# A change to a kernel

A Trainium2 kernel in raw Bass. Each change is traced through the code before it is run; then its result is given, and at the end why.

## The kernel

This version passes the check below. Parts that the changes do not touch are left out, as marked.

~~~python
import math
from contextlib import ExitStack
import numpy as np
import concourse.bass as bass
from concourse import mybir
IMG, PATCH, CH = 224, 16, 12
SIDE = IMG // PATCH
HALF = PATCH // 2
GRP = 4
NG = CH // GRP
XP = GRP * SIDE * 2
XF = HALF * IMG
D = 192
HEADS, HD = 12, 16
PAIRS = HEADS // 2
TXT = 32
T = SIDE * SIDE + TXT
TT = T // 2
IMG1 = SIDE * SIDE - TT
C = D // 2
C1 = C + 1
E, TOPK, HID = 8, 2, 512
NEG = -1e30
FAR = 1 << 20
RW = 204
COL_W, COL_ID = D, D + E
LN_EPS, RMS_EPS = 1e-5, 1e-6
SUB = 4
ROWS = TT * SUB
def capacity(tokens):
    return int(math.ceil(1.25 * TOPK * tokens / E))
# ... lines 32 to 58 left out
    filler = np.zeros((TT, 2, 2, RW), np.uint32)
    for par in range(2):
# ... lines 61 to 77 left out
CONST_NAMES = ["cos", "sin", "ident", "mask_q0", "mask_q1", "mask_k", "sel", "split", "small",
               "before", "patch", "filler"]
class Batch:
    def __init__(self, half, par, lag=0):
        self.par = (par - lag) % 2
        self.half = half + (par - lag) // 2
        self.b = 2 * half + (par - lag)
    def ago(self, n):
        return Batch(self.half, self.par, n)
def wait(eng, sem, value):
    if not (isinstance(value, int) and value <= 0):
        eng.wait_ge(sem, value)
def hold(eng, sem, value, held):
    if not (isinstance(value, int) and value <= 0):
        eng.wait_ge(sem, value)
        eng.sem_inc(held, 1)
def build(nc, x, txt, chan_w, norm_scale, norm_bias, w_attn, b_attn, w_proj, b_proj, sinks,
          rezero, gate_t, w13_t, w2_t, norm_w_t, const, out):
    fp32, fp32r, bf16 = mybir.dt.float32, mybir.dt.float32r, mybir.dt.bfloat16
    u32 = mybir.dt.uint32
    ALU, ACT, AX = mybir.AluOpType, mybir.ActivationFunctionType, mybir.AxisListType
    B = x.shape[0]
    TOKENS = B * T
    CAP = capacity(TOKENS)
    SLOTS = E * CAP
    FILLS = CAP // T
    TILES = CAP // ROWS
    assert FILLS * T == CAP and TILES * ROWS == CAP and TILES % 2 == 0 and B % 2 == 0
    assert CAP % (2 * T) == 0
    moe_rows = nc.dram_tensor("moe_rows", [SLOTS + ROWS, RW], fp32).ap()
    ctx = ExitStack()
    with ctx:
        def sb(name, shape, dt=fp32):
            return ctx.enter_context(nc.sbuf_tensor(name, shape, dt))
        def sem(name):
            return ctx.enter_context(nc.semaphore(name))
        bank = [ctx.enter_context(nc.psum_tensor(f"bank{i}", [128, 512], fp32)) for i in range(8)]
# ... lines 115 to 125 left out
        before = sb("before", [TT, TT], bf16)
        ones = sb("ones", [TT, TT], bf16)
        patch = sb("patch", [XP, SIDE])
        filler = sb("filler", [TT, 2, 2, RW], u32)
# ... lines 130 to 197 left out
        taken = 0
        def view(parts, a, b):
            nonlocal taken
            taken += a * b
            assert taken <= 2 * NG * XF
            return arena[0:parts, taken - a * b:taken].rearrange("p (a b) -> p a b", a=a)
        w_raw = view(128, 2, 2 * HID)
        xr = [view(TT, SUB, RW) for _ in range(2)]
        z = view(TT, SUB, 256)
        act_g = view(128, 2, ROWS)
        hid = view(128, 4, ROWS)
        y = view(TT, SUB, D)
        ys = [view(TT, SUB, D) for _ in range(2)]
        nw = sb("nw", [128, 2])
        w_hi = [sb(f"w_hi{i}", [128, 2, 2 * HID], fp32r) for i in range(2)]
        w_lo = [sb(f"w_lo{i}", [128, 2, 2 * HID], fp32r) for i in range(2)]
        w_dn = [prob[:, 4 * D * i:4 * D * (i + 1)].rearrange("p (j n) -> p j n", j=4) for i in range(2)]
        sq = prob[0:TT, 8 * D:(8 + SUB) * D].rearrange("p (s n) -> p s n", s=SUB)
        ssum = sb("ssum", [TT, SUB])
        rms = sb("rms", [TT, SUB])
        rms2 = sb("rms2", [TT, SUB])
        za_hi = sb("za_hi", [128, ROWS], fp32r)
        za_lo = sb("za_lo", [128, ROWS], fp32r)
        zb_hi = sb("zb_hi", [128, ROWS], fp32r)
        zb = sb("zb", [128, ROWS], fp32r)
        w_slot = sb("w_slot", [TT, SUB])
        who = [sb(f"who{i}", [TT, SUB], u32) for i in range(2)]
        loaded = sem("loaded")
        staged = sem("staged")
        unstaged = sem("unstaged")
        cleared = sem("cleared")
        prepared = sem("prepared")
# ... lines 230 to 232 left out
        held = sem("held")
# ... lines 234 to 239 left out
        spare_set = sem("spare_set")
# ... lines 241 to 276 left out
        w_loaded = sem("w_loaded")
        w_rounded = sem("w_rounded")
        w_split = sem("w_split")
        rows_loaded = [sem(f"rows_loaded{i}") for i in range(2)]
        squared, rms_sum, rms_made, z_scaled, z_made = (sem(n) for n in ("squared", "rms_sum", "rms_made", "z_scaled", "z_made"))
        za_turned, zb_turned = sem("za_turned"), sem("zb_turned")
        za_rounded, zb_rounded = sem("za_rounded"), sem("zb_rounded")
        za_split, zb_split = sem("za_split"), sem("zb_split")
        gate_up = [sem(f"gate_up{j}") for j in range(4)]
        silued = sem("silued")
        hid_made = [sem(f"hid_made{j}") for j in range(4)]
        down = sem("down")
        y_added, y_weighted = sem("y_added"), sem("y_weighted")
        added = [sem(f"added{i}") for i in range(2)]
        N_SMALL = 21
        MASKS = 5
        def setup_sync(sp):
            for dst, src in (
                (cos[:, :, :], const["cos"]), (sin[:, :, :], const["sin"]), (ident[:, :], const["ident"]),
# ... lines 296 to 304 left out
            ):
                with nc.allow_non_contiguous_dma(reason="columns of a few vectors"):
                    sp.dma_start(dst, src).then_inc(loaded, 16)
            for g in range(NG):
                sp.dma_start(chan[:, g, :], chan_w[GRP * g:GRP * (g + 1), :].unsqueeze(1)
                             .to_broadcast([GRP, SIDE * 2, D])).then_inc(loaded, 16)
            sp.wait_ge(cleared, 1)
            sp.dma_start(w_out[0:C, :, :], w_proj.rearrange("(c p) n -> p c n", p=C)).then_inc(loaded, 16)
# ... lines 313 to 316 left out
            for n, (name, parts, width) in enumerate((("mask_q0", TT, 4 * TT), ("mask_q1", TT, 2 * T),
# ... lines 318 to 321 left out
                if len(src.shape) == 3:
                    src = src.rearrange("p a b -> p (a b)")
                sp.dma_start(staging[0:parts, 0:width], src).then_inc(staged, 16)
            sp.wait_ge(loaded, 16 * N_SMALL)
            sp.dma_start(out[TOKENS:TOKENS + ROWS, :].rearrange("(p s) n -> p s n", s=SUB),
                         filler[:, 0, 0, 0:D].bitcast(fp32).unsqueeze(1).to_broadcast([TT, SUB, D])
                         ).then_inc(spare_set, 16)
            sp.dma_start(moe_rows[SLOTS:SLOTS + ROWS, :].rearrange("(a p s) n -> p a (s n)", p=TT, s=2),
                         filler[:, 0:ROWS // T, :, :].bitcast(fp32).rearrange("p a s n -> p a (s n)")
                         ).then_inc(spare_set, 16)
            sp.wait_ge(folded, 1)
            sp.dma_start(w_qkv[C:C1, 1, :], b_fold[:, :]).then_inc(bias_placed, 16)
        x_img = x.rearrange("b (g c) (q r) w -> b (c q) g (r w)", g=NG, r=HALF)
        out_b = out[0:TOKENS, :].rearrange("(b t p) n -> b p t n", t=2, p=TT)
        rows_e = moe_rows[0:SLOTS, :].rearrange("(e f p s) n -> f p e (s n)", e=E, p=TT, s=2)
        def load_image(sp, at):
            wait(sp, x_pooled, NG * (at.b - 1))
            sp.dma_start(xin[at.par][:, :, :], x_img[at.b, :, :, :]).then_inc(x_loaded[at.par], 16)
        def load_text(sp, at):
            wait(sp, ln1_done, at.b - 1)
            wait(sp, h_kept, at.b - 1)
            sp.dma_start(h[at.par][IMG1:TT, 1, :], txt[at.b, :, :]).then_inc(txt_loaded[at.par], 16)
        def fill_slots(sp, at):
            wait(sp, filled[at.par], 16 * at.half)
            sp.dma_start(rows_e[at.b, :, :, :],
                         filler[:, at.par, :, :].bitcast(fp32).rearrange("p s n -> p (s n)")
                         .unsqueeze(1).to_broadcast([TT, E, 2 * RW])).then_inc(filled[at.par], 16)
        def store_h2(sp, at):
            sp.wait_ge(h2_made, at.b + 1)
            sp.dma_start(out_b[at.b, :, :, :], h2[at.par][:, :, :]).then_inc(h2_stored[at.par], 16)
        def setup_vector(dve):
            n = 0
            def done(ins):
                nonlocal n
                n += 1
                ins.then_inc(step0, 1)
            nc.vector.memset(sink_key[:, :], 0.0)
            nc.vector.memset(minus_half[:, :], -0.5)
            nc.vector.memset(w_out[:, :, :], 0.0).then_inc(cleared, 1)
            for tile in (w_qkv[C:C1, :, :], k_t[:, :, :, :].bitcast(fp32), q_t[:, :, :].bitcast(fp32),
                         shift[:, :, :], seen[:, :], val[0][:, :, :, :], val[1][:, :, :, :], row[0][:, :, :],
                         row[1][:, :, :]):
                nc.vector.memset(tile, 0.0)
            done(nc.vector.memset(ones[:, :], 1.0))
            dve.wait_ge(step0, n)
            for tile in (xn[:, :, :, C:C1], yn[:, :, :, C:C1], shift[:, :, 2 * HEADS:2 * HEADS + 2],
                         val[0][:, :, :, HD:HD + 1], val[1][:, :, :, HD:HD + 1]):
                nc.vector.memset(tile, 1.0)
            dve.wait_ge(loaded, 16 * N_SMALL)
            for k, (dst, parts, width) in enumerate((
                    (mask_q0[:, :, :], TT, 4 * TT), (mask_q1[:, :, :], TT, 2 * T), (mask_k[:, :, :], TT, 4 * TT),
                    (sel[:, :, :], 128, HEADS * (TT + 1)), (before[:, :], TT, TT))):
                dve.wait_ge(staged, 16 * (k + 1))
                src = staging[0:parts, 0:width]
                if len(dst.shape) == 3:
                    src = src.rearrange("p (a b) -> p a b", a=dst.shape[1])
                nc.vector.tensor_copy(dst, src).then_inc(unstaged, 1)
            nc.vector.tensor_copy(ident_r[:, :], ident[:, :])
            nc.vector.tensor_scalar(sink_tok[:, :], sink_tok[:, :], 4.0, None, ALU.mult)
            done(nc.vector.tensor_scalar(sink_ones[:, :], sink_key[:, :], 4.0, None, ALU.mult))
            nc.vector.tensor_copy(token[:, :], small[0:TT, 2 * E:2 * E + 2])
            dve.wait_ge(step0, n)
            done(nc.vector.tensor_copy(sink_hi[:, :], sink_ones[:, :]))
            dve.wait_ge(step0, n)
            done(nc.vector.scalar_tensor_tensor(out=sink_ones[:, :], in0=sink_hi[:, :].bitcast(fp32), scalar=split[:, 3:4],
                                                in1=sink_ones[:, :], op0=ALU.mult, op1=ALU.add))
            dve.wait_ge(step0, n)
            dve.wait_ge(unstaged, 4)
            sink_col = staging[:, 0:HEADS]
            dve.wait_ge(unstaged, 5)
            done(nc.vector.tensor_copy(sink_col, sel[:, :, TT:TT + 1].bitcast(fp32).rearrange("p a b -> p (a b)")))
            dve.wait_ge(step0, n)
            sink_at = sel[:, :, TT:TT + 1].rearrange("p a b -> p (a b)")
            done(nc.vector.tensor_tensor(sink_at, sink_ones[:, :], sink_col, ALU.add))
            dve.wait_ge(fold_done, 1)
            nc.vector.tensor_tensor(b_fold[:, 0:288], bank[0][0:1, 0:288], b_row[:, 0:288], ALU.add)
            nc.vector.tensor_tensor(b_fold[:, 288:576], bank[1][0:1, 0:288], b_row[:, 288:576],
                                    ALU.add).then_inc(folded, 1)
            for c in range(2):
                nc.vector.tensor_scalar(w_qkv[0:C, c, :], w_qkv[0:C, c, :], scale_col[:, c:c + 1], None, ALU.mult)
            nc.vector.tensor_scalar(w_out[:, :, :], w_out[:, :, :], rez[:, 0:1], None,
                                    ALU.mult).then_inc(prepared, 1)
            dve.wait_ge(prepared, 1)
            dve.wait_ge(step0, n)
        def setup_tensor(pe):
            pe.wait_ge(loaded, 16 * N_SMALL)
            for half in range(2):
                for c in range(2):
                    last = nc.tensor.matmul(bank[half][0:1, 0:288], bias_col[:, c:c + 1],
                                            w_qkv[0:C, c, 288 * half:288 * (half + 1)],
                                            start=(c == 0), stop=(c == 1))
            last.then_inc(fold_done, 1)
            pe.wait_ge(prepared, 1)
            pe.wait_ge(bias_placed, 16)
        TURNS = (0, 3, 1, 4, 2, 5)
        def pool_image(dve, at, g):
            if g == 0:
                dve.wait_ge(x_loaded[at.par], 16 * (at.half + 1))
                wait(dve, x_spread, at.b - 1)
            ins = nc.vector.tensor_reduce(
                pooled[at.par][:, g, :], xin[at.par][:, g, :].rearrange("p (r j c) -> p j r c", r=HALF, c=PATCH),
                AX.XY, ALU.add)
            ins.then_inc(x_pooled, 1)
        def norm1_stats(dve, at):
# ... lines 426 to 436 left out
            nc.vector.tensor_scalar(var1[:, :], mv1[:, :, 1:2].rearrange("p a b -> p (a b)"), LN_EPS, None,
                                    ALU.add).then_inc(ln1_step, 1)
        def norm1_apply(dve, at):
            n = at.b + 1
            dve.wait_ge(ln1_step, 4 * n)
            wait(dve, xn_turned, n - 1)
            for t in range(2):
                ins = nc.vector.tensor_scalar(xn[:, t, :, 0:C], h[at.par][:, t, :].rearrange("p (c k) -> p c k", c=2),
                                              mv1[:, t, 0:1], rstd1[:, t:t + 1], ALU.subtract, ALU.mult)
            ins.then_inc(ln1_done, 1)
        def rotate(dve, at, t):
            n = at.b + 1
            dve.wait_ge(qk_made[t], n)
            wait(dve, qk_rotated[t], 2 * at.b)
            src = bank[6 + t][0:TT, 0:2 * D]
            nc.vector.tensor_tensor(rot_c[:, t, :].rearrange("p (a k) -> p a k", k=8), src.rearrange("p (a k) -> p a k", k=8),
                                    cos[:, t, :].unsqueeze(1).to_broadcast([TT, 48, 8]), ALU.mult)
            nc.vector.tensor_tensor(rot_s[:, t, :].rearrange("p (a k) -> p a k", k=16), src.rearrange("p (a k) -> p a k", k=16),
                                    sin[:, t, :].unsqueeze(1).to_broadcast([TT, 24, 16]), ALU.mult).then_inc(qk_read[t], 1)
        def split_qk(dve, at, r):
            dve.wait_ge(qk_rounded, 6 * at.b + r + 1)
# ... lines 458 to 475 left out
        def max_scores(dve, at, k):
# ... lines 477 to 482 left out
            else:
                kk = k - 3
                dst, src = top[:, 1, 2 * kk:2 * kk + 2], bank[(k + 2) % 4][0:TT, 0:2 * T].rearrange("p (a n) -> p a n", a=2)
            nc.vector.tensor_reduce(dst, src, AX.X, ALU.max).then_inc(maxed[k], 1)
        def make_shift(dve, at):
            n = at.b + 1
# ... lines 489 to 496 left out
        def split_shift(dve, at):
            dve.wait_ge(shift_rounded, at.b + 1)
            nc.vector.scalar_tensor_tensor(out=shift_t[:, :], in0=shift_hi[:, :].bitcast(fp32), scalar=split[:, 2:3],
                                           in1=bank[5][:, 0:T], op0=ALU.mult, op1=ALU.add).then_inc(shift_ready, 1)
        def normalize(dve, at, t):
            n = at.b + 1
            dve.wait_ge(y_turned[t], n)
            src = bank[4 + t][0:TT, 0:3 * 128].rearrange("p (a k) -> p a k", k=32)
            nc.vector.reciprocal(rden[:, t, :], src[:, :, HD:HD + 1].rearrange("p a b -> p (a b)")).then_inc(den_ready, 1)
            dve.wait_ge(den_ready, 2 * at.b + t + 1)
            if t == 0:
# ... lines 508 to 512 left out
        def residual(dve, at):
            n = at.b + 1
            dve.wait_ge(projected, n)
            dve.wait_ge(h_kept, n)
            wait(dve, h2_stored[at.par], 16 * at.half)
            nc.vector.tensor_tensor(h2[at.par][:, :, :], bank[5][0:TT, 0:2 * D].rearrange("p (t n) -> p t n", t=2),
                                    h_keep[:, :, :], ALU.add).then_inc(h2_made, 1)
        def norm2_stats(dve, at):
            n = at.b + 1
# ... lines 522 to 530 left out
            nc.vector.tensor_scalar(var2[:, :], mv2[:, :, 1:2].rearrange("p a b -> p (a b)"), LN_EPS, None,
                                    ALU.add).then_inc(ln2_step, 1)
        def norm2_apply(dve, at):
            n = at.b + 1
            dve.wait_ge(ln2_step, 4 * n)
            wait(dve, scattered[at.par], 64 * at.half)
            for t in range(2):
                ins = nc.vector.tensor_scalar(row[at.par][:, t, 0:D], h2[at.par][:, t, :], mv2[:, t, 0:1], rstd2[:, t:t + 1],
                                              ALU.subtract, ALU.mult)
            ins.then_inc(ln2_done, 1)
        def choose(dve, at):
# ... lines 542 to 560 left out
            wait(dve, seen_counted, at.b)
            nc.vector.tensor_tensor(hot_sum[:, :, :], hot[:, :, 0, :], hot[:, :, 1, :], ALU.add).then_inc(hots_summed, 1)
        def weigh(dve, at):
            n = at.b + 1
# ... lines 565 to 602 left out
        def spread_patches(pool, at):
            wait(pool, h_summed, at.b)
            for g in range(NG):
                pool.wait_ge(x_pooled, NG * at.b + g + 1)
                ins = nc.gpsimd.tensor_tensor(spread[:, g, :].rearrange("p (i j) -> p i j", j=SIDE),
                                              pooled[at.par][:, g, :].unsqueeze(1).to_broadcast([XP, SIDE, SIDE]),
                                              patch[:, :].unsqueeze(2).to_broadcast([XP, SIDE, SIDE]), ALU.mult)
            ins.then_inc(x_spread, 1)
        def inverse_std(pool, at, var, rstd, ln_step):
            pool.wait_ge(ln_step, 4 * at.b + 3)
            nc.gpsimd.tensor_tensor(rstd[:, :], var[:, :], minus_half[:, 0:2], ALU.pow).then_inc(ln_step, 1)
# ... lines 614 to 624 left out
        def copy_h(act, at):
            n = at.b + 1
            act.wait_ge(h_summed, n)
            wait(act, ln1_done, at.b - 1)
            wait(act, h_kept, at.b - 1)
            nc.scalar.activation(h[at.par][:, 0, :], bank[6][0:TT, 0:D], ACT.Copy)
            nc.scalar.activation(h[at.par][0:IMG1, 1, :], bank[6][0:IMG1, D:2 * D], ACT.Copy).then_inc(h_copied, 1)
        def keep_h(act, at):
            act.wait_ge(h_copied, at.b + 1)
            act.wait_ge(txt_loaded[at.par], 16 * (at.half + 1))
            wait(act, h2_made, at.b)
            nc.scalar.activation(h_keep[:, :, :], h[at.par][:, :, :], ACT.Copy).then_inc(h_kept, 1)
        def copy_xn(act, at):
            act.wait_ge(xn_turned, at.b + 1)
            wait(act, v_made, at.b)
            nc.scalar.activation(xn_t[:, :, :], bank[7][0:C1, 0:2 * T].rearrange("p (c n) -> p c n", c=2),
                                 ACT.Copy).then_inc(xn_ready, 1)
        def copy_v(act, at):
            act.wait_ge(v_made, at.b + 1)
            wait(act, attended[2], at.b - 1)
            nc.scalar.activation(val[at.par][0:TT, :, :, 0:HD].rearrange("p t a k -> p (t a) k"),
                                 bank[6][0:TT, 0:2 * D].rearrange("p (a k) -> p a k", k=HD), ACT.Copy).then_inc(v_ready, 1)
        def round_qk(act, at, r):
            n = at.b + 1
            act.wait_ge(qk_turned[r], n)
            if r >= 2:
                act.wait_ge(qk_split[r - 2], n)
            else:
                wait(act, qk_split[r + 4], at.b)
            nc.scalar.activation(rounded[r % 2][:, :], bank[r % 4][:, 0:4 * TT], ACT.Copy).then_inc(qk_rounded, 1)
        def round_shift(act, at):
            act.wait_ge(shift_turned, at.b + 1)
            wait(act, shift_ready, at.b)
            nc.scalar.activation(shift_hi[:, :], bank[5][:, 0:T], ACT.Copy).then_inc(shift_rounded, 1)
# ... lines 659 to 671 left out
        def copy_y(act, at):
            act.wait_ge(attended[2], at.b + 1)
            wait(act, y_turned[1], at.b)
            nc.scalar.activation(y_t[:, 0:2, :], bank[4][:, 0:2 * T].rearrange("p (a n) -> p a n", a=2), ACT.Copy)
            nc.scalar.activation(y_t[:, 2, :], bank[5][:, 0:T], ACT.Copy).then_inc(y_copied, 1)
        def copy_yn(act, at):
            act.wait_ge(yn_turned, at.b + 1)
            wait(act, projected, at.b)
            nc.scalar.activation(yn_t[:, :, :], bank[4][0:C1, 0:2 * T].rearrange("p (c n) -> p c n", c=2),
                                 ACT.Copy).then_inc(yn_ready, 1)
        def copy_xf(act, at):
            act.wait_ge(xf_turned, at.b + 1)
            wait(act, gated, at.b)
            nc.scalar.activation(xf_t[:, :, :], bank[4][0:C, 0:2 * T].rearrange("p (c n) -> p c n", c=2),
                                 ACT.Copy).then_inc(xf_ready, 1)
        def exp_gap(act, at):
            act.wait_ge(gaps_made, at.b + 1)
            wait(act, weights_made, at.b)
            nc.scalar.activation(gexp[:, :], gap[:, :], ACT.Exp).then_inc(gate_exp, 1)
# ... lines 691 to 700 left out
        def turn_xn(pe, at):
            n = at.b + 1
            pe.wait_ge(ln1_done, n)
            wait(pe, qk_read[1], at.b)
            for c in range(2):
                for t in range(2):
                    ins = nc.tensor.transpose(bank[7][0:C1, T * c + TT * t:T * c + TT * (t + 1)], xn[:, t, c, :], ident[0:TT, 0:TT])
            ins.then_inc(xn_turned, 1)
        def make_qk(pe, at, t):
            n = at.b + 1
            pe.wait_ge(xn_ready, n)
            for c in range(2):
                ins = nc.tensor.matmul(bank[6 + t][0:TT, 0:2 * D], xn_t[:, c, TT * t:TT * (t + 1)], w_qkv[:, c, 0:2 * D],
                                       start=(c == 0), stop=(c == 1))
            ins.then_inc(qk_made[t], 1)
        def make_v(pe, at):
            n = at.b + 1
            pe.wait_ge(qk_read[0], n)
            for t in range(2):
                for c in range(2):
                    ins = nc.tensor.matmul(bank[6][0:TT, D * t:D * (t + 1)], xn_t[:, c, TT * t:TT * (t + 1)],
                                           w_qkv[:, c, 2 * D:3 * D], start=(c == 0), stop=(c == 1))
            ins.then_inc(v_made, 1)
# ... lines 724 to 762 left out
        def turn_shift(pe, at):
            n = at.b + 1
            pe.wait_ge(shift_made, n)
            wait(pe, h2_made, at.b)
            for t in range(2):
                ins = nc.tensor.transpose(bank[5][:, TT * t:TT * (t + 1)], shift[:, t, :], ident[0:TT, 0:TT])
            ins.then_inc(shift_turned, 1)
# ... lines 770 to 810 left out
        def after(at, n=1):
            return min(at.b + 1 + n, B) if isinstance(at.b, int) else at.b + 1 + n
        def turn_y(pe, at, t):
            n = at.b + 1
            if t == 0:
                pe.wait_ge(y_copied, n)
            for g in range(3):
                ins = nc.tensor.transpose(bank[4 + t][0:TT, 128 * g:128 * (g + 1)], y_t[:, g, TT * t:TT * (t + 1)], ident[:, :])
            ins.then_inc(y_turned[t], 1)
        def turn_yn(pe, at):
            n = at.b + 1
            pe.wait_ge(y_normed, 2 * n)
            for c in range(2):
                for t in range(2):
                    ins = nc.tensor.transpose(bank[4][0:C1, T * c + TT * t:T * c + TT * (t + 1)], yn[:, t, c, :], ident[0:TT, 0:TT])
            ins.then_inc(yn_turned, 1)
        def project(pe, at):
            n = at.b + 1
            pe.wait_ge(yn_ready, n)
            for t in range(2):
                for c in range(2):
                    ins = nc.tensor.matmul(bank[5][0:TT, D * t:D * (t + 1)], yn_t[:, c, TT * t:TT * (t + 1)], w_out[:, c, :],
                                           start=(c == 0), stop=(c == 1))
            ins.then_inc(projected, 1)
        def turn_xf(pe, at):
            n = at.b + 1
            pe.wait_ge(ln2_done, n)
            for c in range(2):
                for t in range(2):
                    ins = nc.tensor.transpose(bank[4][0:C, T * c + TT * t:T * c + TT * (t + 1)], row[at.par][:, t, C * c:C * (c + 1)],
                                              ident[0:TT, 0:TT])
            ins.then_inc(xf_turned, 1)
        def gate_logits(pe, at):
            n = at.b + 1
            pe.wait_ge(xf_ready, n)
            pe.wait_ge(shift_ready, after(at))
            for t in range(2):
                for c in range(2):
                    ins = nc.tensor.matmul(bank[5][0:TT, E * t:E * (t + 1)], xf_t[:, c, TT * t:TT * (t + 1)], gate[:, c, :],
                                           start=(c == 0), stop=(c == 1))
            ins.then_inc(gated, 1)
# ... lines 852 to 1004 left out
        PEEL = 6
        def steps(eng, step):
            def one(half, par, known):
                i = 2 * half + par if known else None
                step(eng, *(Batch(half, par, lag) if not known or 0 <= i - lag < B else None for lag in range(4)))
            for i in range(PEEL):
                one(i // 2, i % 2, True)
            with eng.Fori(PEEL // 2, B // 2) as half:
                one(half, 0, False)
                one(half, 1, False)
            for i in range(B, B + 3):
                one(i // 2, i % 2, True)
        def pass1_sync(sp):
            def one(half, par, fill, known=None):
                p, a, z = (Batch(half, par, lag) if known is None or 0 <= known - lag < B else None for lag in (0, 1, 3))
                if p:
                    load_image(sp, p)
                if a:
                    load_text(sp, a)
                if fill:
                    fill_slots(sp, p)
                if z:
                    store_h2(sp, z)
            for i in range(PEEL):
                one(i // 2, i % 2, i < FILLS, i)
            with sp.Fori(PEEL // 2, FILLS // 2) as half:
                one(half, 0, True)
                one(half, 1, True)
            with sp.Fori(FILLS // 2, B // 2) as half:
                one(half, 0, False)
                one(half, 1, False)
            for i in range(B, B + 3):
                one(i // 2, i % 2, False, i)
# ... lines 1038 to 1061 left out
        def scatter_waits(pool, z, fill):
            if fill or (fill is None and z.b < FILLS):
                pool.wait_ge(filled[z.par], 16 * (z.half + 1))
            else:
                pool.wait_ge(filled[z.par], 16 * (FILLS // 2))
            scatter_rows(pool, z)
        def scatter_rows(pool, at):
            pool.wait_ge(row_whole, at.b + 1)
            hold(pool, routed, at.b + 1, held)
            for t in range(2):
                for k in range(TOPK):
                    nc.gpsimd.indirect_dma_start(
                        out=moe_rows[0:SLOTS, :],
                        out_offset=bass.IndirectOffsetOnAxis(ap=slot[at.par][:, 2 * t + k:2 * t + k + 1], axis=0),
                        in_=row[at.par][:, t, :], in_offset=None, bounds_check=SLOTS - 1, oob_is_err=False,
                    ).then_inc(scattered[at.par], 16)
        rows_n = moe_rows.rearrange("(n p s) w -> n p s w", p=TT, s=SUB)
        def load_expert(sp, e):
            sp.wait_ge(w_split, e) if not isinstance(e, int) or e else None
            if not isinstance(e, int) or e:
                sp.wait_ge(down, TILES * (e - 1)) if not isinstance(e, int) or e > 1 else None
            for dst, src in ((w_raw[:, 0, :], w13_t[e, 0:128, :]), (w_raw[0:64, 1, :], w13_t[e, 128:D, :]),
                             (w_raw[64:128, 1, :], w13_t[e, 128:D, :]),
                             (nw[:, 0:1], norm_w_t[e, 0:128, :]), (nw[0:64, 1:2], norm_w_t[e, 128:D, :]),
                             (nw[64:128, 1:2], norm_w_t[e, 128:D, :])):
                sp.dma_start(dst, src).then_inc(w_loaded, 16)
        def load_down(sp, e, par):
            sp.dma_start(w_dn[par][:, :, :], w2_t[e, :, :].rearrange("(j p) n -> p j n", p=128)).then_inc(w_loaded, 16)
        def load_rows(sp, n, par, pair):
            wait(sp, y_weighted, n - 1)
            wait(sp, z_made, n - 1)
            sp.dma_start(xr[par][:, :, :], rows_n[n, :, :, :]).then_inc(rows_loaded[par], 16)
        def round_expert(act, e, par):
            act.wait_ge(w_loaded, 112 * (e + 1))
            wait(act, down, TILES * (e - 1))
            for c in range(2):
                ins = nc.scalar.activation(w_hi[par][:, c, :], w_raw[:, c, :], ACT.Copy, scale=nw[:, c:c + 1])
            ins.then_inc(w_rounded, 1)
        def split_expert(dve, e, par):
            dve.wait_ge(w_rounded, e + 1)
            for c in range(2):
                ins = nc.vector.scalar_tensor_tensor(out=w_lo[par][:, c, :], in0=w_raw[:, c, :], scalar=nw[:, c:c + 1],
                                                     in1=w_hi[par][:, c, :].bitcast(fp32), op0=ALU.mult, op1=ALU.subtract)
            ins.then_inc(w_split, 1)
        def square_rows(act, n, par, pair):
            act.wait_ge(rows_loaded[par], 16 * (pair + 1))
            wait(act, rms_sum, n)
            for s in range(SUB):
                ins = nc.scalar.activation(sq[:, s, :], xr[par][:, s, 0:D], ACT.Square, accum_out=ssum[:, s:s + 1])
            ins.then_inc(squared, 1)
        def make_z(dve, n, par):
            dve.wait_ge(squared, n + 1)
            nc.vector.tensor_scalar(rms[:, :], ssum[:, :], 1.0 / D, RMS_EPS / 4.0, ALU.mult, ALU.add).then_inc(rms_sum, 1)
            dve.wait_ge(rms_made, n + 1)
            wait(dve, zb_turned, n)
            for s in range(SUB):
                ins = nc.vector.tensor_scalar(z[:, s, 0:D], xr[par][:, s, 0:D], rms2[:, s:s + 1], None, ALU.mult)
            ins.then_inc(z_scaled, 1)
            dve.wait_ge(z_scaled, n + 1)
            nc.vector.tensor_copy(z[:, :, D:256], z[:, :, 128:D]).then_inc(z_made, 1)
        def turn_z(pe, n):
            pe.wait_ge(z_made, n + 1)
            wait(pe, za_split, n)
            wait(pe, zb_split, n)
            for s in range(SUB):
                ins = nc.tensor.transpose(bank[4][:, TT * s:TT * (s + 1)], z[:, s, 0:128], ident[0:TT, 0:TT])
            ins.then_inc(za_turned, 1)
            for s in range(SUB):
                ins = nc.tensor.transpose(bank[5][:, TT * s:TT * (s + 1)], z[:, s, 128:256], ident[0:TT, 0:TT])
            ins.then_inc(zb_turned, 1)
        def round_z(act, n):
            act.wait_ge(za_turned, n + 1)
            nc.scalar.activation(za_hi[:, :], bank[4][:, 0:ROWS], ACT.Copy).then_inc(za_rounded, 1)
            act.wait_ge(zb_turned, n + 1)
            nc.scalar.activation(zb_hi[:, :], bank[5][:, 0:ROWS], ACT.Copy).then_inc(zb_rounded, 1)
        def split_z(dve, n):
            dve.wait_ge(za_rounded, n + 1)
            nc.vector.tensor_tensor(za_lo[:, :], bank[4][:, 0:ROWS], za_hi[:, :].bitcast(fp32), ALU.subtract).then_inc(za_split, 1)
            dve.wait_ge(zb_rounded, n + 1)
            nc.vector.tensor_copy(zb[0:64, :], zb_hi[0:64, :].bitcast(fp32))
            nc.vector.tensor_tensor(zb[64:128, :], bank[5][64:128, 0:ROWS], zb_hi[64:128, :].bitcast(fp32),
                                    ALU.subtract).then_inc(zb_split, 1)
        def expert_up(pe, n, e_par, j):
            if j == 0:
                pe.wait_ge(za_split, n + 1)
# ... lines 1147 to 1160 left out
            ins.then_inc(gate_up[j], 1)
        def silu(act, n, j):
            act.wait_ge(gate_up[j], n + 1)
            if j >= 2:
                act.wait_ge(hid_made[j - 2], n + 1)
            else:
                wait(act, hid_made[j + 2], n)
            nc.scalar.activation(act_g[:, j % 2, :], bank[2 * (j % 2)][:, 0:ROWS], ACT.Silu).then_inc(silued, 1)
        def make_hid(dve, n, j):
            dve.wait_ge(silued, 4 * n + j + 1)
            if j == 0:
                wait(dve, down, n)
            nc.vector.tensor_tensor(hid[:, j, :], bank[2 * (j % 2) + 1][:, 0:ROWS], act_g[:, j % 2, :], ALU.mult).then_inc(hid_made[j], 1)
        def expert_down(pe, n, e_par):
            wait(pe, y_added, n)
            for j in range(4):
                pe.wait_ge(hid_made[j], n + 1)
                for s in range(SUB):
                    ins = nc.tensor.matmul(bank[6 + s // 2][0:TT, D * (s % 2):D * (s % 2 + 1)], hid[:, j, TT * s:TT * (s + 1)],
                                           w_dn[e_par][:, j, :], start=(j == 0 and s % 2 == 0), stop=(j == 3),
                                           skip_group_check=True)
            ins.then_inc(down, 1)
        def weigh_rows(dve, n, par, pair, e):
            dve.wait_ge(down, n + 1)
            wait(dve, added[par], 16 * SUB * pair)
            for s in range(0, SUB, 2):
                ins = nc.vector.tensor_tensor(y[:, s:s + 2, :], bank[6 + s // 2][0:TT, 0:2 * D].rearrange("p (s n) -> p s n", s=2),
                                              xr[par][:, s:s + 2, 0:D], ALU.add)
            nc.vector.tensor_copy(w_slot[:, :].unsqueeze(2), xr[par][:, :, bass.ds(COL_W + e, 1)])
            nc.vector.tensor_copy(who[par][:, :].unsqueeze(2), xr[par][:, :, COL_ID:COL_ID + 1].bitcast(u32)).then_inc(y_added, 1)
            dve.wait_ge(y_added, n + 1)
            for s in range(SUB):
                ins = nc.vector.tensor_scalar(ys[par][:, s, :], y[:, s, :], w_slot[:, s:s + 1], None, ALU.mult)
            ins.then_inc(y_weighted, 1)
        def inverse_rms(pool, n):
            pool.wait_ge(rms_sum, n + 1)
            nc.gpsimd.tensor_tensor(rms2[:, :], rms[:, :], minus_half[:, 0:SUB], ALU.pow).then_inc(rms_made, 1)
        def add_rows(pool, n, par, pair):
            pool.wait_ge(y_weighted, n + 1)
            if par:
                hold(pool, added[0], 16 * SUB * (pair + 1), held)
            else:
                hold(pool, added[1], 16 * SUB * pair, held)
            for s in range(SUB):
                nc.gpsimd.indirect_dma_start(
                    out=out[:, :], out_offset=bass.IndirectOffsetOnAxis(ap=who[par][:, s:s + 1], axis=0),
                    in_=ys[par][:, s, :], in_offset=None, bounds_check=TOKENS + ROWS - 1, oob_is_err=True,
                    compute_op=ALU.add).then_inc(added[par], 16)
        PT = TILES // 2
        def over_tiles(eng, tile, between=None):
            def expert(e, e_par):
                def pair_of(k):
                    pair = e * PT + k
                    for par in range(2):
                        tile(2 * pair + par, e, e_par, par, pair)
                pair_of(0)
                if between:
                    between(e + 1, 1 - e_par)
                with eng.Fori(1, PT) as k:
                    pair_of(k)
            expert(0, 0)
            expert(1, 1)
            with eng.Fori(1, E // 2) as e2:
                expert(2 * e2, 0)
                expert(2 * e2 + 1, 1)
        def ahead(n, par, pair):
            return n + 1, 1 - par, pair + par
        block = ctx.enter_context(nc.Block())
        @block.sync
        def _(sp):
            setup_sync(sp)
            pass1_sync(sp)
            sp.wait_ge(x_pooled, NG * B)
            sp.wait_ge(attended[2], B)
            load_expert(sp, 0)
            load_down(sp, 0, 0)
            for par in range(2):
                sp.wait_ge(scattered[par], 64 * (B // 2))
            load_rows(sp, 0, 0, 0)
            def tile(n, e, e_par, par, pair):
                n1, par1, pair1 = ahead(n, par, pair)
                sp.wait_ge(z_made, n)
                sp.wait_ge(y_weighted, n)
                sp.dma_start(xr[par1][:, :, :], rows_n[n1, :, :, :]).then_inc(rows_loaded[par1], 16)
            def between(e, par):
                hold(sp, w_split, e, held)
                hold(sp, down, TILES * (e - 1), held)
                for dst, src in ((w_raw[:, 0, :], w13_t[e, 0:128, :]), (w_raw[0:64, 1, :], w13_t[e, 128:D, :]),
                                 (w_raw[64:128, 1, :], w13_t[e, 128:D, :]),
                                 (nw[:, 0:1], norm_w_t[e, 0:128, :]), (nw[0:64, 1:2], norm_w_t[e, 128:D, :]),
                                 (nw[64:128, 1:2], norm_w_t[e, 128:D, :]),
                                 (w_dn[par][:, :, :], w2_t[e, :, :].rearrange("(j p) n -> p j n", p=128))):
                    sp.dma_start(dst, src).then_inc(w_loaded, 16)
            over_tiles(sp, tile, between)
        @block.gpsimd
        def _(pool):
            pool.wait_ge(prepared, 1)
            pass1_gpsimd(pool)
            for par in range(2):
                pool.wait_ge(h2_stored[par], 16 * (B // 2))
            pool.wait_ge(spare_set, 32)
            inverse_rms(pool, 0)
            def tile(n, e, e_par, par, pair):
                inverse_rms(pool, n + 1)
                add_rows(pool, n, par, pair)
            over_tiles(pool, tile)
            for par in range(2):
                pool.wait_ge(added[par], 16 * SUB * E * PT)
        @block.vector
        def _(dve):
            setup_vector(dve)
            steps(dve, step_vector)
            split_expert(dve, 0, 0)
            make_z(dve, 0, 0)
            split_z(dve, 0)
            def tile(n, e, e_par, par, pair):
                n1, par1, pair1 = ahead(n, par, pair)
                make_hid(dve, n, 0)
                make_hid(dve, n, 1)
                make_z(dve, n1, par1)
                make_hid(dve, n, 2)
                make_hid(dve, n, 3)
                split_z(dve, n1)
                weigh_rows(dve, n, par, pair, e)
            over_tiles(dve, tile, lambda e, par: split_expert(dve, e, par))
        @block.scalar
        def _(act):
            act.wait_ge(prepared, 1)
            steps(act, step_scalar)
            round_expert(act, 0, 0)
            square_rows(act, 0, 0, 0)
            round_z(act, 0)
            def tile(n, e, e_par, par, pair):
                n1, par1, pair1 = ahead(n, par, pair)
                silu(act, n, 0)
                silu(act, n, 1)
                square_rows(act, n1, par1, pair1)
                silu(act, n, 2)
                silu(act, n, 3)
                round_z(act, n1)
            over_tiles(act, tile, lambda e, par: round_expert(act, e, par))
        @block.tensor
        def _(pe):
            setup_tensor(pe)
            steps(pe, step_tensor)
            pe.wait_ge(w_split, 1)
            turn_z(pe, 0)
            def tile(n, e, e_par, par, pair):
                if par == 0:
                    pe.wait_ge(w_split, e + 1)
                for j in range(4):
                    expert_up(pe, n, e_par, j)
                turn_z(pe, n + 1)
                expert_down(pe, n, e_par)
            over_tiles(pe, tile)
def kernel(**inputs):
    import concourse.bacc as bacc
    from concourse.bass_utils import run_bass_kernel_spmd
    def host(name):
        return np.asarray(inputs[name])
# ... lines 1321 to 1339 left out
    for name, a in list(arrays.items()) + [("const_" + k, v) for k, v in fixed.items()]:
        a = np.ascontiguousarray(a)
        feeds[f"in_{name}"] = a
        aps[name] = nc.dram_tensor(f"in_{name}", a.shape, mybir.dt.from_np(a.dtype), kind="ExternalInput").ap()
    out = nc.dram_tensor("out", [tokens + ROWS, D], mybir.dt.float32, kind="ExternalOutput").ap()
# ... lines 1345 to 1348 left out
~~~

## The check

Each version is built for the chip and then run in the instruction-level simulator with its race detector on. The run must end, and the outputs must be finite and agree with the reference within bounds. A version can fail by a data race, a semaphore race, a deadlock, NaN or inf, wrong values, a read of memory that it has not written, or a refusal by the build. The simulator fills memory that was never written with NaN and refuses most reads of bytes that still belong to an earlier tile.

## Change 1, to the kernel above

~~~diff
--- before.py
+++ after.py
@@ -104,7 +104,7 @@
     TILES = CAP // ROWS
     assert FILLS * T == CAP and TILES * ROWS == CAP and TILES % 2 == 0 and B % 2 == 0
     assert CAP % (2 * T) == 0
-    moe_rows = nc.dram_tensor("moe_rows", [SLOTS + ROWS, RW], fp32).ap()
+    moe_rows = nc.dram_tensor("moe_rows", [SLOTS + 2 * ROWS, RW], fp32).ap()
     ctx = ExitStack()
     with ctx:
         def sb(name, shape, dt=fp32):
@@ -206,7 +206,7 @@
         z = view(TT, SUB, 256)
         act_g = view(128, 2, ROWS)
         hid = view(128, 4, ROWS)
-        y = view(TT, SUB, D)
+        xw = view(TT, SUB, D)
         ys = [view(TT, SUB, D) for _ in range(2)]
         nw = sb("nw", [128, 2])
         w_hi = [sb(f"w_hi{i}", [128, 2, 2 * HID], fp32r) for i in range(2)]
@@ -220,7 +220,7 @@
         za_lo = sb("za_lo", [128, ROWS], fp32r)
         zb_hi = sb("zb_hi", [128, ROWS], fp32r)
         zb = sb("zb", [128, ROWS], fp32r)
-        w_slot = sb("w_slot", [TT, SUB])
+        w_slot = [sb(f"w_slot{i}", [TT, SUB]) for i in range(2)]
         who = [sb(f"who{i}", [TT, SUB], u32) for i in range(2)]
         loaded = sem("loaded")
         staged = sem("staged")
@@ -286,7 +286,7 @@
         silued = sem("silued")
         hid_made = [sem(f"hid_made{j}") for j in range(4)]
         down = sem("down")
-        y_added, y_weighted = sem("y_added"), sem("y_weighted")
+        numbered, x_weighted, y_weighted = sem("numbered"), sem("x_weighted"), sem("y_weighted")
         added = [sem(f"added{i}") for i in range(2)]
         N_SMALL = 21
         MASKS = 5
@@ -326,9 +326,9 @@
             sp.dma_start(out[TOKENS:TOKENS + ROWS, :].rearrange("(p s) n -> p s n", s=SUB),
                          filler[:, 0, 0, 0:D].bitcast(fp32).unsqueeze(1).to_broadcast([TT, SUB, D])
                          ).then_inc(spare_set, 16)
-            sp.dma_start(moe_rows[SLOTS:SLOTS + ROWS, :].rearrange("(a p s) n -> p a (s n)", p=TT, s=2),
-                         filler[:, 0:ROWS // T, :, :].bitcast(fp32).rearrange("p a s n -> p a (s n)")
-                         ).then_inc(spare_set, 16)
+            sp.dma_start(moe_rows[SLOTS:SLOTS + 2 * ROWS, :].rearrange("(a p s) n -> p a (s n)", p=TT, s=2),
+                         filler[:, 0, :, :].bitcast(fp32).rearrange("p s n -> p (s n)").unsqueeze(1)
+                         .to_broadcast([TT, 2 * ROWS // T, 2 * RW])).then_inc(spare_set, 16)
             sp.wait_ge(folded, 1)
             sp.dma_start(w_qkv[C:C1, 1, :], b_fold[:, :]).then_inc(bias_placed, 16)
         x_img = x.rearrange("b (g c) (q r) w -> b (c q) g (r w)", g=NG, r=HALF)
@@ -1076,20 +1076,14 @@
                         in_=row[at.par][:, t, :], in_offset=None, bounds_check=SLOTS - 1, oob_is_err=False,
                     ).then_inc(scattered[at.par], 16)
         rows_n = moe_rows.rearrange("(n p s) w -> n p s w", p=TT, s=SUB)
-        def load_expert(sp, e):
-            sp.wait_ge(w_split, e) if not isinstance(e, int) or e else None
-            if not isinstance(e, int) or e:
-                sp.wait_ge(down, TILES * (e - 1)) if not isinstance(e, int) or e > 1 else None
+        def load_expert(sp, e, par):
             for dst, src in ((w_raw[:, 0, :], w13_t[e, 0:128, :]), (w_raw[0:64, 1, :], w13_t[e, 128:D, :]),
                              (w_raw[64:128, 1, :], w13_t[e, 128:D, :]),
                              (nw[:, 0:1], norm_w_t[e, 0:128, :]), (nw[0:64, 1:2], norm_w_t[e, 128:D, :]),
-                             (nw[64:128, 1:2], norm_w_t[e, 128:D, :])):
+                             (nw[64:128, 1:2], norm_w_t[e, 128:D, :]),
+                             (w_dn[par][:, :, :], w2_t[e, :, :].rearrange("(j p) n -> p j n", p=128))):
                 sp.dma_start(dst, src).then_inc(w_loaded, 16)
-        def load_down(sp, e, par):
-            sp.dma_start(w_dn[par][:, :, :], w2_t[e, :, :].rearrange("(j p) n -> p j n", p=128)).then_inc(w_loaded, 16)
-        def load_rows(sp, n, par, pair):
-            wait(sp, y_weighted, n - 1)
-            wait(sp, z_made, n - 1)
+        def load_rows(sp, n, par):
             sp.dma_start(xr[par][:, :, :], rows_n[n, :, :, :]).then_inc(rows_loaded[par], 16)
         def round_expert(act, e, par):
             act.wait_ge(w_loaded, 112 * (e + 1))
@@ -1110,8 +1104,6 @@
                 ins = nc.scalar.activation(sq[:, s, :], xr[par][:, s, 0:D], ACT.Square, accum_out=ssum[:, s:s + 1])
             ins.then_inc(squared, 1)
         def make_z(dve, n, par):
-            dve.wait_ge(squared, n + 1)
-            nc.vector.tensor_scalar(rms[:, :], ssum[:, :], 1.0 / D, RMS_EPS / 4.0, ALU.mult, ALU.add).then_inc(rms_sum, 1)
             dve.wait_ge(rms_made, n + 1)
             wait(dve, zb_turned, n)
             for s in range(SUB):
@@ -1119,6 +1111,22 @@
             ins.then_inc(z_scaled, 1)
             dve.wait_ge(z_scaled, n + 1)
             nc.vector.tensor_copy(z[:, :, D:256], z[:, :, 128:D]).then_inc(z_made, 1)
+        def mean_square(dve, n, par, e):
+            dve.wait_ge(squared, n + 1)
+            hold(dve, y_weighted, n - 1, held)
+            nc.vector.tensor_copy(w_slot[par][:, :].unsqueeze(2), xr[par][:, :, bass.ds(COL_W + e, 1)])
+            nc.vector.tensor_scalar(rms[:, :], ssum[:, :], 1.0 / D, RMS_EPS / 4.0, ALU.mult, ALU.add).then_inc(rms_sum, 1)
+        def take_numbers(dve, n, par, pair):
+            dve.wait_ge(rows_loaded[par], 16 * (pair + 1))
+            wait(dve, added[par], 16 * SUB * pair)
+            nc.vector.tensor_copy(who[par][:, :].unsqueeze(2),
+                                  xr[par][:, :, COL_ID:COL_ID + 1].bitcast(u32)).then_inc(numbered, 1)
+        def weigh_x(act, n, par):
+            act.wait_ge(rms_sum, n + 1)
+            wait(act, y_weighted, n)
+            for s in range(SUB):
+                ins = nc.scalar.activation(xw[:, s, :], xr[par][:, s, 0:D], ACT.Copy, scale=w_slot[par][:, s:s + 1])
+            ins.then_inc(x_weighted, 1)
         def turn_z(pe, n):
             pe.wait_ge(z_made, n + 1)
             wait(pe, za_split, n)
@@ -1172,7 +1180,7 @@
                 wait(dve, down, n)
             nc.vector.tensor_tensor(hid[:, j, :], bank[2 * (j % 2) + 1][:, 0:ROWS], act_g[:, j % 2, :], ALU.mult).then_inc(hid_made[j], 1)
         def expert_down(pe, n, e_par):
-            wait(pe, y_added, n)
+            wait(pe, y_weighted, n)
             for j in range(4):
                 pe.wait_ge(hid_made[j], n + 1)
                 for s in range(SUB):
@@ -1180,23 +1188,20 @@
                                            w_dn[e_par][:, j, :], start=(j == 0 and s % 2 == 0), stop=(j == 3),
                                            skip_group_check=True)
             ins.then_inc(down, 1)
-        def weigh_rows(dve, n, par, pair, e):
+        def weigh_rows(dve, n, par):
             dve.wait_ge(down, n + 1)
-            wait(dve, added[par], 16 * SUB * pair)
-            for s in range(0, SUB, 2):
-                ins = nc.vector.tensor_tensor(y[:, s:s + 2, :], bank[6 + s // 2][0:TT, 0:2 * D].rearrange("p (s n) -> p s n", s=2),
-                                              xr[par][:, s:s + 2, 0:D], ALU.add)
-            nc.vector.tensor_copy(w_slot[:, :].unsqueeze(2), xr[par][:, :, bass.ds(COL_W + e, 1)])
-            nc.vector.tensor_copy(who[par][:, :].unsqueeze(2), xr[par][:, :, COL_ID:COL_ID + 1].bitcast(u32)).then_inc(y_added, 1)
-            dve.wait_ge(y_added, n + 1)
+            dve.wait_ge(x_weighted, n + 1)
             for s in range(SUB):
-                ins = nc.vector.tensor_scalar(ys[par][:, s, :], y[:, s, :], w_slot[:, s:s + 1], None, ALU.mult)
+                ins = nc.vector.scalar_tensor_tensor(
+                    out=ys[par][:, s, :], in0=bank[6 + s // 2][0:TT, D * (s % 2):D * (s % 2 + 1)], scalar=w_slot[par][:, s:s + 1],
+                    in1=xw[:, s, :], op0=ALU.mult, op1=ALU.add)
             ins.then_inc(y_weighted, 1)
         def inverse_rms(pool, n):
             pool.wait_ge(rms_sum, n + 1)
             nc.gpsimd.tensor_tensor(rms2[:, :], rms[:, :], minus_half[:, 0:SUB], ALU.pow).then_inc(rms_made, 1)
         def add_rows(pool, n, par, pair):
             pool.wait_ge(y_weighted, n + 1)
+            pool.wait_ge(numbered, n + 1)
             if par:
                 hold(pool, added[0], 16 * SUB * (pair + 1), held)
             else:
@@ -1212,12 +1217,14 @@
                 def pair_of(k):
                     pair = e * PT + k
                     for par in range(2):
-                        tile(2 * pair + par, e, e_par, par, pair)
+                        next_e = e + 1 if par and isinstance(k, int) and k == PT - 1 else e
+                        tile(2 * pair + par, e, e_par, par, pair, next_e)
                 pair_of(0)
                 if between:
                     between(e + 1, 1 - e_par)
-                with eng.Fori(1, PT) as k:
+                with eng.Fori(1, PT - 1) as k:
                     pair_of(k)
+                pair_of(PT - 1)
             expert(0, 0)
             expert(1, 1)
             with eng.Fori(1, E // 2) as e2:
@@ -1232,25 +1239,20 @@
             pass1_sync(sp)
             sp.wait_ge(x_pooled, NG * B)
             sp.wait_ge(attended[2], B)
-            load_expert(sp, 0)
-            load_down(sp, 0, 0)
+            load_expert(sp, 0, 0)
             for par in range(2):
                 sp.wait_ge(scattered[par], 64 * (B // 2))
-            load_rows(sp, 0, 0, 0)
-            def tile(n, e, e_par, par, pair):
-                n1, par1, pair1 = ahead(n, par, pair)
-                sp.wait_ge(z_made, n)
-                sp.wait_ge(y_weighted, n)
-                sp.dma_start(xr[par1][:, :, :], rows_n[n1, :, :, :]).then_inc(rows_loaded[par1], 16)
+            for par in range(2):
+                load_rows(sp, par, par)
+            def tile(n, e, e_par, par, pair, next_e):
+                sp.wait_ge(z_made, n + 1)
+                sp.wait_ge(x_weighted, n + 1)
+                sp.wait_ge(numbered, n + 1)
+                load_rows(sp, n + 2, par)
             def between(e, par):
                 hold(sp, w_split, e, held)
                 hold(sp, down, TILES * (e - 1), held)
-                for dst, src in ((w_raw[:, 0, :], w13_t[e, 0:128, :]), (w_raw[0:64, 1, :], w13_t[e, 128:D, :]),
-                                 (w_raw[64:128, 1, :], w13_t[e, 128:D, :]),
-                                 (nw[:, 0:1], norm_w_t[e, 0:128, :]), (nw[0:64, 1:2], norm_w_t[e, 128:D, :]),
-                                 (nw[64:128, 1:2], norm_w_t[e, 128:D, :]),
-                                 (w_dn[par][:, :, :], w2_t[e, :, :].rearrange("(j p) n -> p j n", p=128))):
-                    sp.dma_start(dst, src).then_inc(w_loaded, 16)
+                load_expert(sp, e, par)
             over_tiles(sp, tile, between)
         @block.gpsimd
         def _(pool):
@@ -1260,7 +1262,7 @@
                 pool.wait_ge(h2_stored[par], 16 * (B // 2))
             pool.wait_ge(spare_set, 32)
             inverse_rms(pool, 0)
-            def tile(n, e, e_par, par, pair):
+            def tile(n, e, e_par, par, pair, next_e):
                 inverse_rms(pool, n + 1)
                 add_rows(pool, n, par, pair)
             over_tiles(pool, tile)
@@ -1270,18 +1272,21 @@
         def _(dve):
             setup_vector(dve)
             steps(dve, step_vector)
+            mean_square(dve, 0, 0, 0)
+            make_z(dve, 0, 0)
             split_expert(dve, 0, 0)
-            make_z(dve, 0, 0)
             split_z(dve, 0)
-            def tile(n, e, e_par, par, pair):
+            take_numbers(dve, 0, 0, 0)
+            def tile(n, e, e_par, par, pair, next_e):
                 n1, par1, pair1 = ahead(n, par, pair)
+                mean_square(dve, n1, par1, next_e)
                 make_hid(dve, n, 0)
-                make_hid(dve, n, 1)
                 make_z(dve, n1, par1)
-                make_hid(dve, n, 2)
-                make_hid(dve, n, 3)
+                for j in range(1, 4):
+                    make_hid(dve, n, j)
                 split_z(dve, n1)
-                weigh_rows(dve, n, par, pair, e)
+                take_numbers(dve, n1, par1, pair1)
+                weigh_rows(dve, n, par)
             over_tiles(dve, tile, lambda e, par: split_expert(dve, e, par))
         @block.scalar
         def _(act):
@@ -1290,13 +1295,13 @@
             round_expert(act, 0, 0)
             square_rows(act, 0, 0, 0)
             round_z(act, 0)
-            def tile(n, e, e_par, par, pair):
+            def tile(n, e, e_par, par, pair, next_e):
                 n1, par1, pair1 = ahead(n, par, pair)
+                square_rows(act, n1, par1, pair1)
                 silu(act, n, 0)
-                silu(act, n, 1)
-                square_rows(act, n1, par1, pair1)
-                silu(act, n, 2)
-                silu(act, n, 3)
+                weigh_x(act, n, par)
+                for j in range(1, 4):
+                    silu(act, n, j)
                 round_z(act, n1)
             over_tiles(act, tile, lambda e, par: round_expert(act, e, par))
         @block.tensor
@@ -1305,7 +1310,7 @@
             steps(pe, step_tensor)
             pe.wait_ge(w_split, 1)
             turn_z(pe, 0)
-            def tile(n, e, e_par, par, pair):
+            def tile(n, e, e_par, par, pair, next_e):
                 if par == 0:
                     pe.wait_ge(w_split, e + 1)
                 for j in range(4):
~~~

### Trace

1. Hunks in diff order.
- `moe_rows` grows to SLOTS + 2*ROWS.
- View `y` becomes `xw`, same size. `w_slot` becomes two tiles.
- `y_added` goes; `numbered` and `x_weighted` come.
- The spare fill covers 2*ROWS rows from `filler[:, 0]` by broadcast.
- `load_expert` takes in the `w_dn` load; `load_rows` loses its waits.
- `make_z` loses its mean part, which goes to `mean_square` with the `w_slot` copy. `take_numbers` and `weigh_x` are new.
- `expert_down` waits `y_weighted`; `weigh_rows` is one fused op per s; `add_rows` also waits `numbered`.
- `over_tiles` peels pair PT-1 and passes `next_e`.
- SP prefetches n+2. DVE and ACT tile orders change. PE and Pool tiles only gain a parameter.

2. Sizes. T = 196+32 = 228, TT = 114, ROWS = 456. CAP = 71.25*B for even divisions, and TILES must be even. B is not printed; B = 64 fits all asserts: CAP 4560, FILLS 20, TILES 10, PT 5, tiles 0..79. The argument uses this example.

3. Do the loads stay in `moe_rows`? The last tile is n = 79, and SP loads n+2 = 81. `rows_n` has 80+2 = 82 entries, so 81 is the last legal index. The fill has a = 912/228 = 4, and the destination is [114, 4, 408]. The source is [114, 408] unsqueezed and broadcast to [114, 4, 408], so the shapes agree and all 912 rows are written.

4. Are rows of tile 80 read before the fill lands? SP itself never waits `spare_set`. Pool does (`pool.wait_ge(spare_set, 32)`) before `inverse_rms(pool, 0)`. The load of 80 is issued after `z_made` >= 79, which follows `rms_made`, which follows Pool's wait. Ordered. Loads 0 and 1 touch expert 0 slots, after both `scattered` waits.

5. Overwrite of `xr[par]` by load n+2. Readers of tile n are:
- `square_rows` and `weigh_x` on ACT;
- the `w_slot` copy, `make_z` and `take_numbers` on DVE.

SP waits `z_made` n+1, `x_weighted` n+1 and `numbered` n+1. The square is behind `squared`, which `mean_square` waits for. The `w_slot` copy precedes the `rms_sum` instruction in the strict FIFO of VectorE, and `weigh_x` and Pool both wait for that count. `weigh_rows` no longer reads `xr`. Closed for n = 0 (values 1, 1, 1), 40 and 79 alike.

6. `rows_loaded[par]` counts. For tile n the waits are 16*(pair+1), by ACT in `square_rows` and DVE in `take_numbers`. The next DMA on that semaphore is load n+2, issued only after `numbered` n+1 and `x_weighted` n+1, so both waits have passed. No two in-flight DMAs share one of these semaphores, which is the hazard the Trainium skill's DMA page describes. Tile 80 needs `rows_loaded[0]` = 656: 41 loads (0, 2, ..., 80), all issued by tile 78. Load 81 has no waiter, but nobody touches `xr[1]` afterwards, and its former readers are done.

7. `w_slot[par]`, written for tile n. Previous readers are `weigh_x(n-2)` and `weigh_rows(n-2)`. `hold(dve, y_weighted, n - 1, held)` covers the second, and the second waited `x_weighted` n-1, covering the first. For n = 0 and 1 the value is <= 0 and skipped with no earlier reader. The new reads come after `rms_sum` n+1 on ACT and, on DVE, after `rms_made` n+1. No visible wait uses `held`.

8. Does `next_e` pick the right column? The `w_slot` of tile n+1 is copied in tile n. With par 0, the next tile is in the same pair: e. With par 1 and k = 0 or symbolic k in 1..PT-2, the next pair is in the same expert: e. With k = PT-1 (an int), par 1: e+1. That is correct at 9->10 and at 19->20, also for symbolic e. At tile 79 it reads column COL_W+8 = COL_ID of tile 80, within RW = 204 (192+8 = 200). That `w_slot` is never consumed.

9. `rms`, `rms2`, `ssum`. `mean_square(n+1)` overwrites `rms` after DVE passed `rms_made` n+1 in `make_z(n)`. Pool writes `rms2` for n+1 after `rms_sum` n+2, which comes after DVE waited `z_scaled` n+1. `square_rows(n+1)` waits `rms_sum` n+1 before touching `ssum`. All close.

10. `who[par]` and `ys[par]`. `take_numbers(n+1)` waits `added[par1]` >= 64*pair1, i.e. the adds of tile n-1 in full. For n+1 = 2: par 0, pair 1, value 64, tile 0's four DMAs. `weigh_rows(n+1)` writes `ys[par1]` later on DVE, so it inherits that wait. `add_rows` reads `who` only after `numbered` n+1. The next increment of that `added` needs `numbered` n+2, after the DVE wait, so the wait cannot be met by other increments. Pool's `hold` pattern still alternates parity.

11. `xw`. Written by ACT after `y_weighted` n (last reader `weigh_rows(n-1)`), read by DVE after `x_weighted` n+1. It lies where `y` lay; the first ACT write follows `rms_sum` 1, which DVE issues after all of pass 1, and SP's loads follow `x_pooled`. The arena sum is unchanged; the extra `w_slot` is 16 bytes of data per partition.

12. Can the new order stall? Tile n, in order:
- ACT `square_rows(n+1)` needs load n+1, issued in SP tile n-1 after `z_made` n, `x_weighted` n, `numbered` n. All belong to earlier DVE/ACT tiles.
- DVE `mean_square(n+1)` needs that square and `y_weighted` n, from tile n-1.
- ACT `silu(0)` needs `expert_up(0)`; `weigh_x(n)` needs only `rms_sum` n+1 and `y_weighted` n.
- DVE `make_z(n+1)` needs Pool `inverse_rms(n+1)`, behind `add_rows(n-1)`, which needs `y_weighted` n, `numbered` n and older adds.
- `make_hid(1)` now follows `make_z`; `silu(3)` and later up steps wait on it, but nothing `make_z` waits for does.
- PE `turn_z(n+1)`, ACT `round_z`, DVE `split_z`, `take_numbers`, then `weigh_rows` behind `down`.

No cycle. Prologue: `make_z(0)` before `split_expert(0)` needs ACT's square and Pool only; PE's `w_split` 1 comes next. Parts of `expert_up` are left out; its operands and `hid_made` order are unchanged.

13. Expert loads. `between` keeps both holds and the same seven DMAs, so 112 per expert holds; it still runs after pair 0. The peeled last pair leaves trip counts 1 + 3 + 1 = 5.

14. PSUM and operands. `expert_down(n)` waits `y_weighted` n, so banks 6 and 7 are read out first. The fused op takes one PSUM input and one SBUF input, both [114, 192], with a [114, 1] fp32 scalar; the Trainium skill's PSUM page limits VectorE to one PSUM tensor input, which is met. `ACT.Copy` with a pointer scale already appears in `round_expert`. w*bank + w*x equals w*(bank + x) up to rounding.

15. Weighing. No fault found. The riskiest access is the deeper prefetch into `xr[par]`; it is closed by the three SP waits at n+1. Residual doubt lies in the unwaited last load and left-out lines. The forecast is a pass.

Verdict before the run: it passes the check (chance of passing: 87 in 100).

### Result

The version failed with a semaphore race.

~~~text
SemaphoreRace: The program ends on core 0 but no engine of the core is ordered after these semaphore increments. Wait for each on core 0 before the program ends (a plain Pool drain also waits for Pool's own DMAs):
  semaphore $225 rows_loaded1: SP (I-641) (incremented it to 656)
~~~

## Trying a fix

The message says that SP raised `rows_loaded1` to 656 and that nothing is ordered after that increment before the program ends. 656 is 16 * 41. Change 1 makes the prologue load tiles 0 and 1, and `load_rows(sp, n + 2, par)` in tiles 0 to 79 load tiles 2 to 81, so each parity gets 41 loads. Parity 0 ends with tile 80, which `square_rows` and `take_numbers` wait for at 656. Parity 1 ends with tile 81, but its last consumer is tile 79, at 640. Step 6 noticed the missing waiter and passed over it. The repair can supply a wait for the 41st parity 1 load. SP, which issues it, can wait once after `over_tiles`, leaving the prefetch as it is.

~~~diff
--- before.py
+++ after.py
@@ -1255,4 +1255,5 @@
                 load_expert(sp, e, par)
             over_tiles(sp, tile, between)
+            sp.wait_ge(rows_loaded[1], 16 * (E * PT + 1))
         @block.gpsimd
         def _(pool):
~~~

The new wait asks for 16 * (8 * 5 + 1) = 656, exactly the final count, so SP is ordered after the load of tile 81. It cannot deadlock, because every load of that parity has been issued before it and no later work depends on SP. Parity 0 already has its waits. The remaining risk is a fault in the reordered tile work that the first message hid, or an effect of left-out lines; a pass is likely. Chance of passing: 90 in 100.

The patched version passed the check.

The pass confirms that load 81 was left open and that the final SP wait for 656 on `rows_loaded[1]` closes it. This is a cure: SP now waits for the transfer itself to land. It gives up no part of the prefetch, since the wait follows the last issue. Parity 0 needs no such line. The patched version was not run on a chip, and the simulator's pass does not show what an open load does there.

## Why change 1 failed

The check's message gives the deciding rule: some engine of the core must be ordered after each DMA's increment before the program ends, whether or not the data is used. Before the change the last prefetch was load 80, for which `square_rows(act, n1, par1, pair1)` waited. The Trainium skill's DMA page puts completion at the full count. Outputs do not use load 81, so harm on a chip is unclear.

The trace in hindsight. Step 6 reached the exact place: "Load 81 has no waiter, but nobody touches `xr[1]` afterwards". It judged the load as a buffer hazard and let an unconsumed transfer stay open. The check lists semaphore races separately. Step 15 repeated it as "the unwaited last load" and still forecast a pass.

The printed code showed the contrast: Pool ends with `pool.wait_ge(added[par], 16 * SUB * E * PT)`, draining its own DMAs. Step 6 compared the final count with the largest wait for parity 0; the same comparison for parity 1 gives the failure. The example size of step 2 and the arithmetic of step 6 agree with the message.

To carry over. When a change deepens a DMA prefetch, compare each load semaphore's final value with the largest value any engine waits for, per parity. Under this check, some engine must be ordered after every DMA's completion before the program ends, even if nobody uses the data. A wait for the final count does that, and for Pool's own DMAs the message also names a plain Pool drain.
